# A change to a kernel

A Trainium2 kernel in raw Bass for eight cores. Each change is traced through the code before it is run; then its result is given, and at the end why.

## The inputs

From the reference program:

~~~python
kernel_name = 'mk_conv_seq_d4_conv_nchw512_r4_8c0bff'
~~~

The reference program's inputs, by name, type and shape, before any split over the cores:

~~~text
x: float32 [16, 128, 16, 16]
L0_conv_lpu_w: float32 [128, 1, 3, 3]
L0_conv_qkv_w: float32 [384, 128]
L0_conv_out_w: float32 [128, 128]
L0_conv_cpb_w1: float32 [128, 2]
L0_conv_cpb_w2: float32 [16, 128]
L0_conv_logits_scale: float32 [16, 1, 1]
L0_conv_gamma1: float32 [128]
L0_conv_beta1: float32 [128]
L0_conv_gamma2: float32 [128]
L0_conv_beta2: float32 [128]
L0_conv_pw1_w: float32 [512, 128]
L0_conv_dw_w: float32 [512, 1, 3, 3]
L0_conv_pw2_w: float32 [128, 512]
L0_conv_sr_scale: float32 []
L0_conv_sr_bias: float32 []
L0_conv_rs1: float32 [128]
L0_conv_rs2: float32 [128]
L1_conv_w1s: float32 [32, 128, 1, 1]
L1_conv_w1a: float32 [32, 32, 1, 1]
L1_conv_w2s: float32 [32, 32, 3, 3]
L1_conv_w2a: float32 [32, 32, 3, 3]
L1_conv_w3s: float32 [128, 32, 1, 1]
L1_conv_w3a: float32 [128, 128, 1, 1]
L1_conv_g1: float32 [32]
L1_conv_b1: float32 [32]
L1_conv_m1: float32 [32]
L1_conv_v1: float32 [32]
L1_conv_g2: float32 [32]
L1_conv_b2: float32 [32]
L1_conv_m2: float32 [32]
L1_conv_v2: float32 [32]
L1_conv_g3: float32 [128]
L1_conv_b3: float32 [128]
L1_conv_m3: float32 [128]
L1_conv_v3: float32 [128]
L2_conv_q1_w: float32 [64, 128]
L2_conv_q1_b: float32 [64]
L2_conv_bn1_g: float32 [64]
L2_conv_bn1_b: float32 [64]
L2_conv_bn1_m: float32 [64]
L2_conv_bn1_v: float32 [64]
L2_conv_q2_w: float32 [32, 64]
L2_conv_q2_b: float32 [32]
L2_conv_bn2_g: float32 [32]
L2_conv_bn2_b: float32 [32]
L2_conv_bn2_m: float32 [32]
L2_conv_bn2_v: float32 [32]
L2_conv_p1_w: float32 [64, 64]
L2_conv_p1_b: float32 [64]
L2_conv_fus_w: float32 [128, 128, 3, 3]
L2_conv_fus_b: float32 [128]
L2_conv_bn3_g: float32 [128]
L2_conv_bn3_b: float32 [128]
L2_conv_bn3_m: float32 [128]
L2_conv_bn3_v: float32 [128]
L2_conv_gamma: float32 [1]
L3_conv_Wq: float32 [128, 128]
L3_conv_bq: float32 [128]
L3_conv_Wk: float32 [128, 128]
L3_conv_bk: float32 [128]
L3_conv_Wv: float32 [128, 128]
L3_conv_bv: float32 [128]
L3_conv_Wo: float32 [128, 128]
L3_conv_bo: float32 [128]
~~~

## The kernel

This version passes the check below. Parts that the changes do not touch are left out, as marked.

~~~python
import math
from contextlib import ExitStack
import numpy as np
import concourse.bass as bass
from concourse import mybir
F32 = mybir.dt.float32
BF16 = mybir.dt.bfloat16
I32 = mybir.dt.int32
ALU = mybir.AluOpType
ACT = mybir.ActivationFunctionType
AX = mybir.AxisListType
CORES = 8
IMAGES, C, H, W = 16, 128, 16, 16
B = IMAGES // CORES
PX = H * W
NPX = B * PX
PH, PW = H + 2, W + 2
TAPS, CENTRE = 9, 4
NH, HD = 16, 8
WS, SHIFT = 8, 4
WT = WS * WS
HG = 4
RG = NH // HG
# ... lines 24 to 35 stand in the diff
P1 = 32
GR = 4
OS = P1 // GR
C2, C4 = C // 2, C // 4
TXW = C2 + C + C4
EW = C + C4
KX = 3
LN_EPS, BN_EPS, NORM_MIN = 8e-8, 1e-5, 1e-12
ROOT2 = float(np.float32(math.sqrt(2.0)))
PAR = ["lpu"] * TAPS + ["g1", "b1", "g2", "b2", "rs1", "rs2", "srs", "srb", "ls"] \
    + ["v"] * 6 + ["g"] * 6 + ["m"] * 6 + ["b"] * 6 + ["cb"] * 6 + ["p1b", "gamma", "bq", "bk", "bo", "bv"]
# ... lines 47 to 50 left out
ACT_OUT = {o for i, o in enumerate(P1 * j + k for k in range(P1) for j in range(GR)) if i * 13 % 32 < 13}
# ... lines 52 to 60 left out
class Chain:
    def __init__(self, eng, sem):
        self.eng, self.sem, self.n = eng, sem, 0
    def mark(self, ins):
        self.n += 1
        ins.then_inc(self.sem, 1)
        return self.n
    def wait(self, n=None):
        self.eng.wait_ge(self.sem, self.n if n is None else n)
    def link(self, ins):
        self.mark(ins)
        self.wait()
def build(nc, dram, out):
    ctx = ExitStack()
    with ctx:
        def sb(name, shape, dt=F32):
            return ctx.enter_context(nc.sbuf_tensor(name, shape, dt))
        def sem(name):
            return ctx.enter_context(nc.semaphore(name))
# ... lines 80 to 86 left out
        par, ident, cw2 = part["par"], part["ident"], part["cw2"]
        wqkv, same_head, headmask, raw = (part[n] for n in ("wqkv", "same_head", "headmask", "raw"))
        wo, pw1 = part["wo"], part["pw1"]
        dwc = part["dwc"].rearrange("p (m t) -> p m t", m=HC)
# ... lines 91 to 93 left out
        q1, l3 = part["q1"], part["l3"]
# ... lines 95 to 98 left out
        ffw = sb("ffw", [C, len(DENSE[0]), TAPS, C])
        narrow = sb("narrow", [C2, KX * C4 + C2])
        q2, p1 = narrow[:, 0:KX * C4], narrow[:, KX * C4:KX * C4 + C2]
        diag = sb("diag", [C, TAPS, C])
# ... lines 103 to 108 left out
        pw2m, pw2c = sb("pw2m", [C, HC, C]), sb("pw2c", [C, HC, C])
        mag, exp2, up, raw2 = (sb(n, [C, RAWW]) for n in ("mag", "exp2", "up", "raw2"))
        shift1, shift2 = sb("shift1", [C, C]), sb("shift2", [KX * P1, KX, C])
        n1a, n2a, n3a = sb("n1a", [C, OS]), sb("n2a", [C, TAPS * OS]), sb("n3a", [C, C])
        w2_sum, half_w1, half_w2, half_w3 = sb("w2_sum", [C, OS]), sb("half_w1", [C, P1]), sb("half_w2", [C, P1]), sb("half_w3", [C, C])
        shift3_sum, half_t3 = sb("shift3_sum", [P1, 1]), sb("half_t3", [P1, C])
# ... lines 115 to 121 stand in the diff
        x1 = sb("x1", [C, B, PX + SHIFT])
        xw = sb("xw", [C, B, 2, PAIR])
        qk_sq, qk_raw = sb("qk_sq", [C, B, 2 * PX]), sb("qk_raw", [C, B, 2 * PX])
        rnorm, selt = sb("rnorm", [C, B, C]), sb("selt", [C, C])
        qn, kn = sb("qn", [C, B, PX]), sb("kn", [C, B, PX])
# ... lines 127 to 130 left out
        rsum = sb("rsum", [PAIR, B, 2 * WT])
# ... lines 132 to 134 left out
        hid = sb("hid", [C, SPARSE[-1], PH, PW])
        conv = sb("conv", [C, SPARSE[-1], H, W])
        products = sb("products", [C, B, TAPS, H, W])
        head_sums = products[:].rearrange("p b t y x -> p b (t y x)")[:, :, 0:4 * PX].rearrange("p b (s n) -> p b s n", s=2)
        h2 = sb("h2", [C, HC, B, PX])
# ... lines 140 to 151 left out
        mix = sb("mix", [C2 + 1, C2 + C4])
# ... lines 153 to 164 left out
        PB = ctx.enter_context(nc.psum_tensor("PB", [C, 8, NPX], F32))
        early_in, cpb_in, attn_in, ffn_in, dw_in, adder_in, late_in, narrow_in, tab_out, pos_in, mask_in, stored = (
            sem(n) for n in ("early_in", "cpb_in", "attn_in", "ffn_in", "dw_in", "adder_in", "late_in", "narrow_in", "tab_out", "pos_in", "mask_in", "stored"))
        x_in = [sem(f"x_in{b}") for b in range(B)]
        dve_own, act_own, pool_own = sem("dve_own"), sem("act_own"), sem("pool_own")
        zeroed, ls_dve, diag_dve, diag_act, gate_pe, gate_dve, tab_pe, tab_act, ident_pool, sd_act, halves_dve, pw2_act, pw2m_act, ffw_pool, b2_pe, b2_act, \
            wvo_pe, wvo_act, maskl_pool, zeros_pool = (sem(n) for n in (
                "zeroed", "ls_dve", "diag_dve", "diag_act", "gate_pe", "gate_dve", "tab_pe", "tab_act", "ident_pool", "sd_act", "halves_dve", "pw2_act", "pw2m_act",
                "ffw_pool", "b2_pe", "b2_act", "wvo_pe", "wvo_act", "maskl_pool", "zeros_pool"))
        ls_act, t3_act, xw_pool, raw2_dve, wide_pool, x4p_pool, py2_pool = (sem(n) for n in ("ls_act", "t3_act", "xw_pool", "raw2_dve", "wide_pool", "x4p_pool", "py2_pool"))
        pad_act, lpu_pe, x1_act, x1_dve, selt_pe, qk_pe, qk_dve, v_pe, sq_act, nrm_pe, nrm_act, rnorm_dve, rnorm_pe, kn_dve, qbd_dve, qn_dve, qbd_act, vbd_act, score_pe, top_dve, sub_pe, exp_act, \
# ... lines 176 to 183 stand in the diff
            sem(n) for n in ("c1_pe", "t1_act", "t1_dve", "acc1_pe", "parts_dve", "fold1_pe", "a1_act", "edge_dve", "c2_pe", "t2_act", "t2_dve", "acc2_pe", "fold2_pe", "a2_act",
                             "c3_pe", "t3_dve", "acc3_pe", "sum3_dve", "x4_act"))
        unit_dve, unit_act, used_dve, used_act = (sem(n) for n in ("unit_dve", "unit_act", "used_dve", "used_act"))
        q1_pe, py1_act, fold_pe, mix_dve, q2_pe, py2_act, turn_pe, tx_dve, mixed_pe, mixed_dve, mixed_act, energy_pe, eout_dve, eout_act, fine_pe, low_dve, exp2_act, \
            attn_dve, gw_pe, gw_act, fus_pe, x5_act = (sem(n) for n in (
                "q1_pe", "py1_act", "fold_pe", "mix_dve", "q2_pe", "py2_act", "turn_pe", "tx_dve", "mixed_pe", "mixed_dve", "mixed_act", "energy_pe", "eout_dve",
                "eout_act", "fine_pe", "low_dve", "exp2_act", "attn_dve", "gw_pe", "gw_act", "fus_pe", "x5_act"))
        qk3_pe, vw_pe, q3_act, k3_dve, vw_dve, score3_pe, low3_dve, exp3_act, pix_dve, turn3_pe, pt_act, pt_dve, out3_pe, res_dve = (sem(n) for n in (
            "qk3_pe", "vw_pe", "q3_act", "k3_dve", "vw_dve", "score3_pe", "low3_dve", "exp3_act", "pix_dve", "turn3_pe", "pt_act", "pt_dve", "out3_pe", "res_dve"))
        def col(name, k=0, n=C):
            return par[0:n, COL[name] + k:COL[name] + k + 1]
        def bn(ap, k, lo=0, hi=C):
            return ap[lo:hi, k:k + 1]
        def inside(t, b):
            return t[:, b, 1:1 + H, 1:1 + W]
        def shifted(t, b, tap):
            return t[:, b, tap // KX:tap // KX + H, tap % KX:tap % KX + W]
# ... lines 201 to 205 left out
        def bank(b, k):
            return PB[:, 4 * b + k]
# ... lines 208 to 215 left out
        taps = [CENTRE] + [t for t in range(TAPS) if t != CENTRE]
# ... lines 217 to 234 left out
        def _(sp):
# ... lines 236 to 244 left out
            sp.dma_start(ffw[:].rearrange("p m t o -> p (m t o)"), dram["dw"].partition_broadcast(C)).then_inc(dw_in, 16)
# ... lines 246 to 253 left out
        def _(pool):
# ... lines 255 to 259 left out
            pool.memset(mean_w, 1.0 / C).then_inc(zeroed, 1)
            pool.wait_ge(early_in, 16)
            pool.tensor_copy(ident_b[:, :], ident).then_inc(ident_pool, 1)
            pool.tensor_scalar(bias_keys[0:WT].rearrange("k p (w i) -> k (p w) i", w=2), ident[0:WT, 0:WT].unsqueeze(1).to_broadcast([WT, 4, WT]), 16.0, None, ALU.mult).then_inc(ident_pool, 1)
# ... lines 264 to 269 left out
                    pool.wait_ge(x1_dve, 1)
                for p in range(2):
                    pool.tensor_copy(xw[:, b, p].rearrange("p (w y x) -> p w y x", w=2, y=WS), window_pair(b, p)).then_inc(xw_pool, 1)
            pool.wait_ge(attn_in, 16)
            pool.wait_ge(ls_act, 1)
# ... lines 275 to 298 stand in the diff
            pool.wait_ge(x4p_pool, B)
            for b in range(B):
                pool.wait_ge(py2_act, b + 1)
                for k in range(KX):
                    if b + k:
                        pool.wait_ge(py2_pool, KX * b + k)
                    lo, at = C4 * k, 2 + PW + 1 - k
                    dst = py2[lo:lo + C4, b, at:at + H * PW].rearrange("p (y x) -> p y x", x=PW)[:, :, 0:W]
                    pool.tensor_copy(dst, rows(py2_row[lo:lo + C4, b])).then_inc(py2_pool, 1)
        @block.scalar
        def _(act):
# ... lines 310 to 314 left out
            act.activation(lscale, lscale, ACT.Exp).then_inc(ls_act, 1)
            for t in DIAG_ACT:
                act.activation(diag[:, t], ident, ACT.Copy, scale=col("lpu", t)).then_inc(diag_act, 1)
# ... lines 318 to 325 left out
            act.activation(bn_sd, par[:, COL["v"]:COL["v"] + BNS], ACT.Sqrt, bias=eps_bn).then_inc(sd_act, 1)
# ... lines 327 to 332 left out
            for b in range(B):
                act.wait_ge(qk_dve, b + 1)
                act.activation(qk_sq[:, b], qk_raw[:, b], ACT.Square).then_inc(sq_act, 1)
            act.wait_ge(nrm_pe, B)
            act.activation(rnorm[:].rearrange("p b n -> p (b n)"), PB[:, 7, 0:B * C], ACT.Sqrt).then_inc(nrm_act, 1)
            def half_masks(b):
                act.wait_ge(qn_dve, b + 1)
                for h in range(2 if b == 0 else HG):
                    act.activation(qbd[:, b, h], qn[:, b], ACT.Copy, scale=maskl[:, h:h + 1]).then_inc(qbd_act, 1)
# ... lines 342 to 346 left out
            def exps(b):
                for r in range(RG):
                    act.wait_ge(sub_pe, RG * b + r + 1)
                    act.activation(prob[:, b, r].rearrange("k p h i -> k (p h i)"), bank(b, r), ACT.Exp).then_inc(exp_act, 1)
            def residual(b):
                act.activation(res[:, b], x1[:, b, 0:PX], ACT.Identity, bias=col("b1"), scale=col("rs1")).then_inc(res_act, 1)
            def reorder(eng, b, half):
                dst = ot[:, b, (1 - half) * C:(1 - half) * C + C].rearrange("c (i p t) -> c p i t", i=4, p=2)
                return eng(dst, bank(b, 1 + half)[:, 0:C].rearrange("c (p i t) -> c p i t", p=2, i=4))
# ... lines 356 to 359 left out
            act.activation(junk, junk, ACT.Exp)
            act.wait_ge(maskl_pool, 1)
            half_masks(0)
            half_masks(1)
            act.wait_ge(x1_dve, 1)
            residual(0)
# ... lines 366 to 376 stand in the diff
            act.activation(pw2c[:], pw2m[:], ACT.Copy, scale=col("srs"))
            exps(1)
            act.wait_ge(b2_pe, 1)
            act.copy(y_bias, bank(0, 0)[:, NPX - 1:NPX]).then_inc(b2_act, 1)
            act.wait_ge(pv_pe, 2)
            reorder(act.copy, 0, 0).then_inc(ot_act, 1)
            act.activation(junk, junk, ACT.Sqrt)
            def norm1(b):
                act.wait_ge(proj_pe, b + 1)
                act.activation(ln_sq[:, b], bank(b, 3)[:, 0:PX], ACT.Square).then_inc(lsq_act, 1)
                act.wait_ge(var_pe, b + 1)
                act.activation(ln_r[:, b], bank(b, 0)[:, 0:2], ACT.Sqrt, bias=eps_ln).then_inc(sd1_act, 1)
# ... lines 389 to 409 stand in the diff
                act.wait_ge(yvar_pe, b + 1)
                act.activation(ln_r[:, b], bank(b, 1)[:, 0:2], ACT.Sqrt, bias=eps_ln).then_inc(ysd_act, 1)
                act.activation(normed[:, b], bank(b, 2)[:, 0:PX], ACT.Identity, bias=y_bias).then_inc(lnt2_act, 1)
            norm1(0)
# ... lines 414 to 439 stand in the diff
                slot = act_slot[:, i % ACT_SLOTS]
                slot = slot.rearrange("p (b y x) -> p b y x", b=B, y=H) if len(src.shape) == 4 else slot
                slot = slot.rearrange("p (b n) -> p b n", b=B) if len(src.shape) == 3 else slot
                act.activation(slot[:, 0:PX] if len(src.shape) == 2 else slot, src, ACT.Abs, bias=bias, scale=0.5).then_inc(unit_act, 1)
            def first_units(b):
                for _, os, i in layer_units(1, SCALAR, b):
                    distance(t1[:, PX * b:PX * b + PX], n1a[:, os:os + 1], i)
            def first_relu(b):
                act.wait_ge(fold1_pe, b + 1)
                act.activation(a1x[:, b, 1:1 + H], rows(PB[0:KX * P1, 4 * b + 1, 0:PX]), ACT.Relu, bias=bn(bn_bias, 0, 0, KX * P1),
                               scale=bn(bn_nscale, 0, 0, KX * P1)).then_inc(a1_act, 1)
            act.wait_ge(zeroed, 11)
            act.wait_ge(c1_pe, 1)
            act.copy(t1[:, 0:PX], bank(0, 0)[:, 0:PX]).then_inc(t1_act, 1)
# ... lines 454 to 459 stand in the diff
            act.copy(inside(t2p, 0), rows(bank(0, 2)[:, 0:PX])).then_inc(t2_act, 1)
            act.wait_ge(t1_dve, 1)
            first_units(1)
            first_relu(1)
# ... lines 464 to 467 left out
            act.activation(junk, junk, ACT.Exp)
            for b in range(B):
                act.wait_ge(fold2_pe, b + 1)
                act.activation(a2[:, b], PB[0:P1, 5 + b, 0:PX], ACT.Relu, bias=bn(bn_bias, 1, 0, P1), scale=bn(bn_nscale, 1, 0, P1)).then_inc(a2_act, 1)
# ... lines 472 to 476 left out
            for b in range(B):
                act.wait_ge(sum3_dve, b + 1)
                act.activation(x4[:, b], sum3[:, b], ACT.Relu, bias=bn(bn_bias, 2)).then_inc(x4_act, 1)
            for b in range(B):
                act.wait_ge(q1_pe, b + 1)
                act.activation(py1[0:C2, b], PB[0:C2, 4 * b, 0:PX], ACT.Relu, bias=bn(bn_bias, 3, 0, C2), scale=bn(bn_scale, 3, 0, C2)).then_inc(py1_act, 1)
            act.wait_ge(mixed_pe, 2)
            act.copy(tx[:, 1, :, 0:C2], mixed(1)[:, :, 0:C2]).then_inc(mixed_act, 1)
            act.activation(tx[:, 1, :, C2 + C:TXW], mixed(1)[:, :, C2:C2 + C4], ACT.Relu).then_inc(mixed_act, 1)
            for b in range(B):
                act.wait_ge(q2_pe, b + 1)
                act.activation(py2_row[:, b], PB[0:KX * C4, 4 * b, PX:2 * PX], ACT.Relu, bias=bn(bn_bias, 4, 0, KX * C4), scale=bn(bn_scale, 4, 0, KX * C4)).then_inc(py2_act, 1)
            act.wait_ge(energy_pe, 2)
            act.activation(e_out[:, 1], energy(1), ACT.Identity, bias=col("p1b", 0, C2)).then_inc(eout_act, 1)
            for b in range(B):
                act.wait_ge(low_dve, b + 1)
                act.activation(attn[:, b], fine(b), ACT.Exp, bias=low[:, b:b + 1], scale=-1.0, accum_out=esum[:, b:b + 1]).then_inc(exp2_act, 1)
            for b in range(B):
                act.wait_ge(gw_pe, b + 1)
                act.copy(gw[:, b], PB[0:KX * C4, 4 * b + 1, 0:KX * C]).then_inc(gw_act, 1)
            for b in range(B):
                act.wait_ge(fus_pe, b + 1)
                act.activation(x5[:, b], PB[:, 4 * b + 2, 0:PX], ACT.Relu, bias=bn(bn_bias, 5), scale=bn(bn_scale, 5)).then_inc(x5_act, 1)
            for b in range(B):
                act.wait_ge(qk3_pe, b + 1)
                act.activation(q_s[:, b], PB[:, 4 * b, 0:PX], ACT.Identity, bias=q_bias, scale=float(C) ** -0.5).then_inc(q3_act, 1)
            for b in range(B):
                act.wait_ge(low3_dve, b + 1)
                for h in range(2):
                    act.activation(pix[:, b, h], PB[:, 4 * b + 1, PX * h:PX * h + PX], ACT.Exp, bias=low3[:, b, h:h + 1], accum_out=sum4[:, b, h:h + 1]).then_inc(exp3_act, 1)
# ... lines 507 to 510 left out
        def _(dve):
            own = Chain(dve, dve_own)
            dve.wait_ge(early_in, 16)
            dve.tensor_scalar(lscale, col("ls"), math.log(100.0), None, ALU.min).then_inc(ls_dve, 1)
            dve.scalar_tensor_tensor(diag[:, CENTRE], ident, col("lpu", CENTRE), ident, ALU.mult, ALU.add).then_inc(diag_dve, 1)
            for t in range(TAPS):
                if t != CENTRE and t not in DIAG_ACT:
                    dve.tensor_scalar(diag[:, t], ident, col("lpu", t), None, ALU.mult).then_inc(diag_dve, 1)
# ... lines 519 to 524 left out
            dve.tensor_tensor(gate[:, :], gate[:, :], PB[:, 7, 0:CPB], ALU.mult).then_inc(gate_dve, 1)
            acc = rows(x1[:, 1, 0:PX])
# ... lines 527 to 540 left out
            def normalise(b):
                dve.wait_ge(rnorm_pe, 1)
                dve.wait_ge(qk_dve, b + 1)
                for k, (to, done) in enumerate(((qn, qn_dve), (kn, kn_dve))):
                    dve.tensor_tensor(by_half(to[:, b]), by_half(qk_raw[:, b, PX * k:PX * k + PX]), PB[:, 4 + 2 * k:6 + 2 * k, C * b:C * b + C], ALU.mult).then_inc(done, 1)
# ... lines 546 to 548 left out
            for h in range(2, HG):
                dve.tensor_scalar(qbd[:, 0, h], qn[:, 0], maskl[:, h:h + 1], None, ALU.mult).then_inc(qbd_dve, 1)
# ... lines 551 to 557 left out
            def signs():
                own.link(dve.tensor_scalar(mag[:, :], raw, 0.0, None, ALU.is_gt))
                own.link(dve.scalar_tensor_tensor(mag[:, :], raw, 0.0, mag[:, :], ALU.is_lt, ALU.subtract))
                dve.scalar_tensor_tensor(raw2[:, :], up[:, :], -1.0, mag[:, :], ALU.mult, ALU.mult).then_inc(raw2_dve, 1)
            def batch_norms():
                dve.wait_ge(sd_act, 1)
                own.link(dve.reciprocal(bn_t, bn_sd))
                own.mark(dve.tensor_tensor(bn_scale, par[:, COL["g"]:COL["g"] + BNS], bn_t, ALU.mult))
                own.link(dve.tensor_tensor(bn_bias, par[:, COL["cb"]:COL["cb"] + BNS], par[:, COL["m"]:COL["m"] + BNS], ALU.subtract))
                own.mark(dve.tensor_scalar(bn_nscale, bn_scale, -2.0, None, ALU.mult))
                own.link(dve.tensor_tensor(bn_bias, bn_bias, bn_scale, ALU.mult))
                own.link(dve.tensor_tensor(bn_bias, bn_bias, par[:, COL["b"]:COL["b"] + BNS], ALU.add))
            def halves():
                dve.wait_ge(adder_in, 16)
                for minus, w in ((n1a, w1a), (n2a, w2a), (n3a, w3a)):
                    own.mark(dve.tensor_scalar(minus[:, :], w, -0.5, None, ALU.mult))
                own.link(dve.tensor_reduce(w2_sum[:, :], w2a.rearrange("p (t s) -> p s t", t=TAPS), AX.X, ALU.add))
                for half_w, w in ((half_w1, w1a), (half_w2, w2_sum[:, :])):
                    own.mark(dve.tensor_tensor(half_w[:, :].rearrange("p (g s) -> p g s", g=GR), half8.rearrange("p (g s) -> p g s", g=GR),
                                               w.unsqueeze(1).to_broadcast([C, GR, OS]), ALU.mult))
                own.mark(dve.tensor_tensor(half_w3[:, :], half32, w3a, ALU.mult))
                own.link(dve.tensor_reduce(shift3_sum[:, :], raw2[0:P1, P1 + KX * P1:RAWW], AX.X, ALU.add))
                own.link(dve.tensor_scalar(half_t3[:, :], half32[0:P1], shift3_sum[:, :], None, ALU.mult))
                dve.sem_inc(halves_dve, 1)
            def maximum(b, p):
                dve.wait_ge(score_pe, b + 1)
                dve.tensor_reduce(top[:, b, p], by_head(b, p).rearrange("k r (h i) -> k i r h", h=HG), AX.XY, ALU.max, negate=True).then_inc(top_dve, 1)
            def row_sums(b):
                for s in range(2):
                    dve.wait_ge(exp_act, RG * b + 2 * s + 2)
                    by = prob[:, b].rearrange("k r p h i -> k r (p h i)")
                    own.mark(dve.tensor_tensor(head_sums[:, b, s], by[:, 2 * s], by[:, 2 * s + 1], ALU.add))
            def head_total(b):
                own.wait()
                first = head_sums[:, b, 0]
# ... lines 593 to 600 stand in the diff
                for p in pairs:
                    part = prob[:, b, :, p]
                    dve.tensor_tensor(part, part, rsum[:, b, WT * p:WT * p + WT].unsqueeze(1).unsqueeze(1).to_broadcast([PAIR, RG, HG, WT]), ALU.mult).then_inc(prob_dve, 1)
            def reorder(b):
                dve.wait_ge(pv_pe, 2 * b + 2)
                dst = ot[:, b, 0:C].rearrange("c (i p t) -> c p i t", i=4, p=2)
                dve.tensor_copy(dst, bank(b, 2)[:, 0:C].rearrange("c (p i t) -> c p i t", p=2, i=4)).then_inc(ot_dve, 1)
                dve.wait_ge(ot_dve, b + 1)
                dve.wait_ge(ot_act, b + 1)
                dve.tensor_reduce(ot_sum[:, b], ot[:, b].rearrange("c (n e) -> c e n", e=2), AX.X, ALU.add, negate=True).then_inc(mean_dve, 1)
            def norm1(b):
                dve.wait_ge(sd1_act, b + 1)
                dve.reciprocal(ln_r[:, b], ln_r[:, b]).then_inc(rec1_dve, 1)
            def norm1_end(b):
                dve.wait_ge(rep1_pe, b + 1)
                dve.wait_ge(lnt1_act, b + 1)
                own.link(dve.tensor_tensor(normed[:, b], normed[:, b], bank(b, 0)[:, 0:PX], ALU.mult))
                dve.wait_ge(res_act, b + 1)
                dve.wait_ge(zeroed, 8)
                dve.tensor_tensor(inside(x2p, b), rows(normed[:, b]), rows(res[:, b]), ALU.add).then_inc(x2_dve, 1)
            def depthwise(b, some):
                dve.wait_ge(hid_act, SPARSE[b] + len(DEPTH[b]))
                for k in some:
                    for i, m in enumerate(DEPTH[b]):
                        tap, acc = shifted(hid, SPARSE[b] + i, taps[k]), conv[:, SPARSE[b] + i]
                        if k:
                            own.wait(own.n - len(DEPTH[b]) + 1)
                        own.mark(dve.scalar_tensor_tensor(acc, tap, dwc[:, m, taps[k]:taps[k] + 1], acc if k else tap, ALU.mult, ALU.add))
                if TAPS - 1 in some:
                    own.wait()
                    for i, m in enumerate(DEPTH[b]):
                        acc = conv[:, SPARSE[b] + i]
                        dve.scalar_tensor_tensor(rows(h2[:, m, b]), acc, 0.0, acc, ALU.max, ALU.mult).then_inc(h2_dve, 1)
            def norm2(b):
                dve.wait_ge(ysd_act, b + 1)
                dve.reciprocal(ln_r[:, b], ln_r[:, b]).then_inc(rec2_dve, 1)
            def norm2_end(b):
                dve.wait_ge(rep2_pe, b + 1)
# ... lines 639 to 641 left out
                dve.scalar_tensor_tensor(x3[:, b], normed[:, b], col("g2"), res[:, b], ALU.mult, ALU.add).then_inc(x3_dve, 1)
# ... lines 643 to 651 left out
            row_sums(1)
            reorder(0)
            head_total(1)
            head_reciprocal(1)
            probabilities(1, range(0, 1))
# ... lines 657 to 681 stand in the diff
                slot = dve_slot[:, i % DVE_SLOTS]
                slot = slot.rearrange("p (b y x) -> p b y x", b=B, y=H) if len(src.shape) == 4 else slot
                dve.tensor_scalar(slot[:, 0:PX] if len(src.shape) == 2 and src.shape[-1] == PX else slot, src, w, None, ALU.max).then_inc(unit_dve, 1)
            def first_units(b):
                for _, os, i in layer_units(1, VECTOR, b):
                    distance(t1[:, PX * b:PX * b + PX], w1a[:, os:os + 1], i)
            def first_sums(b):
                dve.wait_ge(acc1_pe, b + 1)
                dve.tensor_copy(parts[:, b], bank(b, 3)[:, 0:PX]).then_inc(parts_dve, 1)
# ... lines 691 to 702 left out
            dve.tensor_copy(t1[:, PX:2 * PX], bank(1, 0)[:, 0:PX]).then_inc(t1_dve, 1)
# ... lines 704 to 708 left out
            dve.tensor_copy(inside(t2p, 1), rows(bank(1, 2)[:, 0:PX])).then_inc(t2_dve, 1)
# ... lines 710 to 723 left out
            for b in range(B):
                dve.scalar_tensor_tensor(sum3[:, b], PB[:, 3, PX * b:PX * b + PX], bn(bn_nscale, 2), x3[:, b], ALU.mult, ALU.add).then_inc(sum3_dve, 1)
            for b in range(B):
                dve.wait_ge(turn_pe, b + 1)
                dve.tensor_copy(tx[:, b, :, C2:C2 + C], PB[:, 4 * b + 1, 0:2 * C].rearrange("p (h n) -> p h n", h=2)).then_inc(tx_dve, 1)
            dve.wait_ge(mixed_pe, 1)
            dve.tensor_copy(tx[:, 0, :, 0:C2], mixed(0)[:, :, 0:C2]).then_inc(mixed_dve, 1)
            dve.tensor_scalar(tx[:, 0, :, C2 + C:TXW], mixed(0)[:, :, C2:C2 + C4], 0.0, None, ALU.max).then_inc(mixed_dve, 1)
            dve.wait_ge(energy_pe, 1)
            dve.tensor_scalar(e_out[:, 0], energy(0), col("p1b", 0, C2), None, ALU.add).then_inc(eout_dve, 1)
# ... lines 734 to 736 left out
            for b in range(B):
                dve.wait_ge(exp2_act, b + 1)
                own.link(dve.reciprocal(erec[:, b:b + 1], esum[:, b:b + 1]))
                dve.tensor_scalar(attn[:, b], attn[:, b], erec[:, b:b + 1], col("gamma"), ALU.mult, ALU.mult).then_inc(attn_dve, 1)
            for b in range(B):
                dve.wait_ge(qk3_pe, b + 1)
                dve.tensor_scalar(k_s[:, b], PB[:, 4 * b + 2, 0:PX], col("bk"), None, ALU.add).then_inc(k3_dve, 1)
# ... lines 744 to 761 left out
        def _(pe):
            mm = pe.matmul
            def keep_warm(k, count, held=False):
                for _ in range(count):
                    mm(PB[:, k], zeros[:, 0:C], zeros[:, :], start=not held, stop=not held, skip_group_check=True)
# ... lines 767 to 793 left out
            def head_norms(b):
                pe.wait_ge(sq_act, b + 1)
                for g in range(GR):
                    ins = mm(PB[P1 * g:P1 * g + P1, 7, C * b:C * b + C], same_head[:, ::HD // 2], qk_sq[:, b, C * g:C * g + C], start=True, stop=True,
                             tile_position=(0, P1 * g), skip_group_check=True)
# ... lines 799 to 806 left out
            def spread_norms():
# ... lines 808 to 810 left out
                for b in range(B):
                    for g in range(GR):
                        ins = mm(PB[:, 4 + g, C * b:C * b + C], selt[P1 * g:P1 * g + P1, :], rnorm[P1 * g:P1 * g + P1, b], start=True, stop=True,
                                 tile_position=(P1 * g, 0), skip_group_check=True)
# ... lines 815 to 829 left out
            def less_maximum(b):
                pe.wait_ge(top_dve, 2 * b + 2)
                for r in range(RG):
                    mm(bank(b, r), ident_b[:, :], top[:, b].unsqueeze(2).to_broadcast([PAIR, 2, HG, WT]), start=False, stop=False, skip_group_check=True).then_inc(sub_pe, 1)
# ... lines 834 to 844 left out
            def project(b):
                pe.wait_ge(ot_act, b + 1)
                pe.wait_ge(ot_dve, b + 1)
                for e in range(2):
                    mm(bank(b, 3)[:, C * e:C * e + C], ot[:, b, e::2], wo, start=e == 0, stop=False, skip_group_check=True)
                pe.wait_ge(mean_dve, b + 1)
                for e in range(2):
                    ins = mm(bank(b, 3)[:, C * e:C * e + C], ot_sum[:, b, e:e + 1].to_broadcast([C, C]), wo_mean[:, :], start=False, stop=e == 1, skip_group_check=True)
                ins.then_inc(proj_pe, 1)
            def variance(b, k, ready, done):
                pe.wait_ge(ready, b + 1)
                for h in range(2):
                    ins = mm(bank(b, k)[:, h:h + 1], ln_sq[:, b, C * h:C * h + C], mean_w, start=True, stop=True)
                ins.then_inc(done, 1)
            def spread(b, k, ready, done):
                pe.wait_ge(ready, b + 1)
                for h in range(2):
                    ins = mm(bank(b, k)[:, C * h:C * h + C], ln_r[:, b, h:h + 1].to_broadcast([C, C]), ident, start=True, stop=True)
                ins.then_inc(done, 1)
# ... lines 864 to 883 left out
            pe.wait_ge(pw2m_act, HC)
            for m in range(HC):
                ins = mm(bank(0, 0)[:, NPX - 1:NPX], pw2m[:, m], col("srb"), start=m == 0, stop=m == HC - 1)
            ins.then_inc(b2_pe, 1)
            keep_warm(3, 4)
            less_maximum(1)
            keep_warm(3, 3)
            attend(0, 0)
            attend(0, 1)
            keep_warm(3, 4)
            project(0)
            keep_warm(1, 3)
            variance(0, 0, lsq_act, var_pe)
            keep_warm(1, 3)
            spread(0, 0, rec1_dve, rep1_pe)
            attend(1, 0)
# ... lines 900 to 909 stand in the diff
                    ins.then_inc(dense_pe, 1)
            def second(b, some):
                pe.wait_ge(hid_act, SPARSE[b + 1])
# ... lines 913 to 950 stand in the diff
            def add(where, g, sel, src, n=NPX, at=0):
                lo, first = P1 * g, (where, g) not in started
                started.add((where, g))
                return mm(PB[lo:lo + P1, where, at:at + n], sel, src, start=first, stop=False, tile_position=(0, lo), skip_group_check=True)
            def gather(layer, b=None):
                for k, (l, tap, u, on, i) in enumerate(v for v in numbered if v[0] == layer and (b is None or v[1] == b)):
                    pe.wait_ge(unit_act if on else unit_dve, i + 1)
                    slot = act_slot[:, i % ACT_SLOTS] if on else dve_slot[:, i % DVE_SLOTS]
                    if l == 3:
                        j = u // P1
                        ins = mm(PB[P1 * j:P1 * j + P1, 3], sel32[:, P1 - 1 - u % P1:2 * P1 - 1 - u % P1], slot, start=False, stop=False,
                                 tile_position=(0, P1 * j), skip_group_check=True)
                    elif l == 2:
                        ins = add(4, k % GR, sel8[:, u], slot)
# ... lines 965 to 967 left out
            def shift_first(b):
                pe.wait_ge(x3_dve, b + 1)
                mm(bank(b, 0)[:, 0:PX], shift1[:, :], x3[:, b], start=True, stop=True).then_inc(c1_pe, 1)
            def first_layer(b):
# ... lines 972 to 975 left out
                pe.wait_ge(used_dve, sum(len(layer_units(1, VECTOR, v)) for v in range(b + 1)))
                pe.wait_ge(used_act, sum(len(layer_units(1, SCALAR, v)) for v in range(b + 1)))
                pe.sem_inc(acc1_pe, 1)
            def fold_first(b):
                pe.wait_ge(parts_dve, b + 1)
                for dx in range(KX):
                    at, src = max(0, 1 - dx), max(0, dx - 1)
                    n = W - abs(dx - 1)
                    ins = mm(rows(PB[P1 * dx:P1 * dx + P1, 4 * b + 1, 0:PX])[:, :, at:at + n], fold[:, 0:P1], rows(parts[:, b])[:, :, src:src + n], start=True, stop=True,
                             tile_position=(0, P1 * dx), skip_group_check=True)
                ins.then_inc(fold1_pe, 1)
            def shift_second(b):
                pe.wait_ge(edge_dve, 2 * b + 2)
                for dy in range(KX):
                    ins = mm(bank(b, 2)[:, 0:PX], shift2[:, dy], a1x[:, b, dy:dy + H], start=dy == 0, stop=dy == KX - 1)
                ins.then_inc(c2_pe, 1)
# ... lines 992 to 1005 stand in the diff
            keep_warm(0, 4)
            shift_second(0)
            shift_first(1)
            first_layer(1)
            for g in range(GR - 1):
                add(4, g, zeros[:, 0:P1], zeros[:, :])
            add(4, 3, half_w2[:, :], ones)
# ... lines 1013 to 1016 left out
            mm(PB[:, 3], half_w3[:, :], ones, start=True, stop=False, skip_group_check=True)
            keep_warm(0, 1)
# ... lines 1019 to 1023 left out
            pe.sem_inc(acc2_pe, 1)
# ... lines 1025 to 1030 left out
            mm(PB[:, 3], half_t3[:, :], a2[:].rearrange("p b n -> p (b n)"), start=False, stop=False, skip_group_check=True)
# ... lines 1032 to 1034 left out
            pe.sem_inc(acc3_pe, 1)
            pe.wait_ge(narrow_in, 16)
            def own_taps(b, some):
                for t in some:
                    mm(PB[:, 4 * b + 2, 0:PX], fus[:, t], shifted(x4p, b, t), start=t == 0, stop=False, skip_group_check=True)
            for b in range(B):
                pe.wait_ge(x4_act, b + 1)
                mm(PB[0:C2, 4 * b, 0:PX], q1, x4[:, b], start=True, stop=True).then_inc(q1_pe, 1)
            for b in range(B):
# ... lines 1044 to 1049 stand in the diff
                    ins = mm(mixed(b)[:, h], py1[:, b, C * h:C * h + C], mix[:, :], start=True, stop=True, skip_group_check=True)
                ins.then_inc(mixed_pe, 1)
            for b in range(B):
                mm(PB[0:KX * C4, 4 * b, PX:2 * PX], q2, py1[0:C2, b], start=True, stop=True).then_inc(q2_pe, 1)
            for b in range(B):
                pe.wait_ge(tx_dve, b + 1)
                pe.wait_ge(mixed_dve if b == 0 else mixed_act, 2)
                for h in range(2):
                    ins = mm(energy(b), tx[:, b, h, 0:C2], tx[:, b, h, C2:TXW], start=h == 0, stop=h == 1)
# ... lines 1059 to 1074 left out
            for b in range(B):
                pe.wait_ge(gw_act, b + 1)
                for dy in range(KX):
                    src = py2[:, b, 2 + PW * dy:2 + PW * dy + H * PW].rearrange("p (y x) -> p y x", x=PW)[:, :, 0:W]
                    ins = mm(PB[:, 4 * b + 2, 0:PX], gw[:, b, C * dy:C * dy + C], src, start=False, stop=dy == KX - 1, skip_group_check=True)
                ins.then_inc(fus_pe, 1)
            pe.wait_ge(wvo_act, 2)
# ... lines 1082 to 1109 left out
def layout(a):
# ... lines 1111 to 1114 left out
    l3 = lambda n: f("L3_conv_" + n)
# ... lines 1116 to 1120 left out
    one = lambda v: np.broadcast_to(np.ravel(v), (C,))
# ... lines 1122 to 1181 left out
~~~

## The check

Each version is built for the chip and then run in the instruction-level simulator with its race detector on. The run must end, and the outputs must be finite and agree with the reference within bounds. A version can fail by a data race, a semaphore race, a deadlock, NaN or inf, wrong values, a read of memory that it has not written, or a refusal by the build. The simulator fills memory that was never written with NaN and refuses most reads of bytes that still belong to an earlier tile.

## Change 1, to the kernel above

~~~diff
--- before.py
+++ after.py
@@ -24,12 +24,13 @@
 PAIR = 2 * WT
 HID = 4 * C
 HC = HID // C
-DENSE, DEPTH = ((0,), (0,)), ((1, 2), (1, 2))
+DENSE, DEPTH = ((0, 1), (0, 1)), ((2, 3), (2, 3))
 SPARSE = [0]
 for depth in DEPTH:
-    SPARSE.append(SPARSE[-1] + len(depth) + 1)
+    SPARSE.append(SPARSE[-1] + len(depth))
 DENSE_CUTS, DEPTH_CUTS = (4, 6), (5, 7)
-PRODUCT_CUT = 2
+NORM2_CUTS, SHIFT_CUT = (4, 7), 5
+SECOND = (0, 2, 3, 1)
 BIASES_FIRST = 3
 SIDE = 2 * WS - 1
 CPB = SIDE ** 2
@@ -115,7 +116,7 @@
         wvo = sb("wvo", [C, C])
         small = sb("small", [C, 64])
         bn_sd, bn_t, bn_scale, bn_bias, bn_nscale = (small[:, 6 * i:6 * i + 6] for i in range(5))
-        lscale, eps_bn, eps_ln, one, y_bias, centre3, q_bias, o_bias, junk, mean_w = (small[:, 30 + i:31 + i] for i in range(10))
+        lscale, eps_bn, eps_ln, one, y_bias, q_bias, o_bias, junk, mean_w = (small[:, 30 + i:31 + i] for i in range(9))
         maskl, pw2_mean = small[:, 40:40 + HG], small[:, 44:44 + HC]
         postab = nc.dram_tensor("postab", (WS, NH, SIDE * WS), F32, kind="Internal").ap()
         xp, x2p = sb("xp", [C, B, PH, PW]), sb("x2p", [C, B, PH, PW])
@@ -176,8 +177,8 @@
             prob_dve, pv_pe, ot_act, ot_dve, mean_dve, proj_pe = (sem(n) for n in (
                 "pad_act", "lpu_pe", "x1_act", "x1_dve", "selt_pe", "qk_pe", "qk_dve", "v_pe", "sq_act", "nrm_pe", "nrm_act", "rnorm_dve", "rnorm_pe", "kn_dve", "qbd_dve", "qn_dve", "qbd_act", "vbd_act", "score_pe",
                 "top_dve", "sub_pe", "exp_act", "prob_dve", "pv_pe", "ot_act", "ot_dve", "mean_dve", "proj_pe"))
-        lsq_act, var_pe, sd1_act, res_act, x2_dve, hid_pe, hid_act, dense_pe, prod_act, sum_pool, h2_act, h2_dve, h23_act, y_pe = (sem(n) for n in (
-            "lsq_act", "var_pe", "sd1_act", "res_act", "x2_dve", "hid_pe", "hid_act", "dense_pe", "prod_act", "sum_pool", "h2_act", "h2_dve", "h23_act", "y_pe"))
+        lsq_act, var_pe, sd1_act, res_act, x2_dve, hid_pe, hid_act, dense_pe, sums_dve, h2_act, h2_dve, y_pe = (sem(n) for n in (
+            "lsq_act", "var_pe", "sd1_act", "res_act", "x2_dve", "hid_pe", "hid_act", "dense_pe", "sums_dve", "h2_act", "h2_dve", "y_pe"))
         rec1_dve, rep1_pe, lnt1_act, rec2_dve, rep2_pe, lnt2_act = (sem(n) for n in ("rec1_dve", "rep1_pe", "lnt1_act", "rec2_dve", "rep2_pe", "lnt2_act"))
         ysq_act, yvar_pe, ysd_act, yres_act, x3_dve = (sem(n) for n in ("ysq_act", "yvar_pe", "ysd_act", "yres_act", "x3_dve"))
         c1_pe, t1_act, t1_dve, acc1_pe, parts_dve, fold1_pe, a1_act, edge_dve, c2_pe, t2_act, t2_dve, acc2_pe, fold2_pe, a2_act, c3_pe, t3_dve, acc3_pe, sum3_dve, x4_act = (
@@ -275,24 +276,23 @@
             pool.tensor_scalar(maskl, headmask, lscale, None, ALU.mult).then_inc(maskl_pool, 1)
             pool.wait_ge(ffn_in, 16)
             pool.wait_ge(dw_in, 16)
-            own.link(pool.tensor_scalar(ffw[:, :, CENTRE], ffw[:, :, CENTRE], 1.0, None, ALU.add))
-            for m in DENSE[0]:
+            own.mark(pool.tensor_scalar(ffw[:, :, CENTRE], ffw[:, :, CENTRE], 1.0, None, ALU.add))
+            def fuse(m):
                 pool.tensor_tensor(ffw[:, m], ffw[:, m], pw1[:, C * m:C * m + C].unsqueeze(1).to_broadcast([C, TAPS, C]), ALU.mult).then_inc(ffw_pool, 1)
+            pool.wait_ge(score_pe, 1)
+            own.wait()
+            fuse(0)
             pool.wait_ge(exp_act, 2)
             for t in (x2p, hid, a1x, t2p, x4p, py2):
                 pool.memset(t[:], 0.0).then_inc(zeroed, 1)
+            pool.wait_ge(sums_dve, 1)
+            fuse(1)
             pool.wait_ge(prob_dve, 2 * B)
             pool.wait_ge(raw2_dve, 1)
             pool.tensor_copy(shift1[:, :].rearrange("p (g o) -> p g o", g=GR), raw2[:, 0:P1].unsqueeze(1).to_broadcast([C, GR, P1])).then_inc(wide_pool, 1)
             for g in range(GR):
                 pool.tensor_copy(shift2[:, :, P1 * g:P1 * g + P1], raw2[0:KX * P1, P1:P1 + KX * P1].rearrange("p (t o) -> p t o", t=KX)).then_inc(wide_pool, 1)
             pool.tensor_scalar(q_bias, col("bq"), float(C) ** -0.5, None, ALU.mult).then_inc(ffw_pool, 1)
-            for b in range(B):
-                for k in range(1, TAPS):
-                    pool.wait_ge(prod_act, TAPS * b + k + 1)
-                    acc = conv[:, SPARSE[b + 1] - 1]
-                    own.link(pool.tensor_tensor(acc, products[:, b, k], acc if k > 1 else products[:, b, 0], ALU.add))
-                pool.sem_inc(sum_pool, 1)
             for b in range(B):
                 pool.wait_ge(x4_act, b + 1)
                 pool.tensor_copy(inside(x4p, b), rows(x4[:, b])).then_inc(x4p_pool, 1)
@@ -366,11 +366,10 @@
             residual(1)
             act.wait_ge(ffn_in, 16)
             act.activation(wo_mean[:, :], wo, ACT.Copy, scale=1.0 / C)
-            act.activation(centre3, dwc[:, 3, CENTRE:CENTRE + 1], ACT.Identity, bias=one).then_inc(pw2_act, 1)
             exps(0)
             for m in range(HC):
                 act.activation(pw2m[:, m], pw2[:, m], ACT.Copy, scale=-1.0 / C, accum_out=pw2_mean[:, m:m + 1]).then_inc(pw2_act, 1)
-            act.wait_ge(pw2_act, HC + 1)
+            act.wait_ge(pw2_act, HC)
             for m in range(HC):
                 act.activation(pw2m[:, m], pw2[:, m], ACT.Identity, bias=pw2_mean[:, m:m + 1]).then_inc(pw2m_act, 1)
             act.wait_ge(pw2m_act, HC)
@@ -389,21 +388,16 @@
                 act.activation(normed[:, b], bank(b, 3)[:, 0:PX], ACT.Copy, scale=col("g1")).then_inc(lnt1_act, 1)
             def hidden(b):
                 act.wait_ge(zeroed, 9)
-                for i, m in enumerate((*DEPTH[b], HC - 1)):
+                for i, m in enumerate(DEPTH[b]):
                     act.wait_ge(hid_pe, SPARSE[b] + i + 1)
                     act.copy(inside(hid, SPARSE[b] + i), rows(bank(b, m)[:, 0:PX])).then_inc(hid_act, 1)
-                act.wait_ge(hid_act, SPARSE[b + 1])
-                act.wait_ge(pw2_act, HC + 1)
-            def chunk3(b, some):
-                for k in some:
-                    t = taps[k]
-                    act.activation(products[:, b, k], shifted(hid, SPARSE[b + 1] - 1, t), ACT.Copy, scale=dwc[:, 3, t:t + 1] if k else centre3).then_inc(prod_act, 1)
             def residual2(b):
                 act.wait_ge(x2_dve, b + 1)
                 act.activation(rows(res[:, b]), inside(x2p, b), ACT.Identity, bias=col("b2"), scale=col("rs2")).then_inc(yres_act, 1)
-            def squared_relu(src, m, b, done):
-                own.link(act.activation(h2[:, m, b], src, ACT.Relu))
-                act.activation(h2[:, m, b], h2[:, m, b], ACT.Square).then_inc(done, 1)
+            def squared_relu(b, m):
+                act.wait_ge(dense_pe, sum(len(d) for d in DENSE[0:b]) + m + 1)
+                own.link(act.activation(h2[:, m, b], bank(b, m)[:, 0:PX], ACT.Relu))
+                act.activation(h2[:, m, b], h2[:, m, b], ACT.Square).then_inc(h2_act, 1)
             def norm2(b):
                 act.wait_ge(y_pe, b + 1)
                 act.activation(ln_sq[:, b], bank(b, 2)[:, 0:PX], ACT.Square, bias=y_bias).then_inc(ysq_act, 1)
@@ -414,26 +408,18 @@
             act.wait_ge(pv_pe, 4)
             reorder(act.copy, 1, 0).then_inc(ot_act, 1)
             hidden(0)
-            chunk3(0, range(0, PRODUCT_CUT))
             norm1(1)
-            chunk3(0, range(PRODUCT_CUT, TAPS))
-            act.wait_ge(dense_pe, 1)
-            squared_relu(bank(0, 0)[:, 0:PX], 0, 0, h2_act)
             residual2(0)
+            squared_relu(0, 0)
             hidden(1)
-            act.wait_ge(sum_pool, 1)
-            squared_relu(conv[:, SPARSE[1] - 1].rearrange("p y x -> p (y x)"), 3, 0, h23_act)
-            chunk3(1, range(TAPS))
-            act.wait_ge(dense_pe, 2)
-            squared_relu(bank(1, 0)[:, 0:PX], 0, 1, h2_act)
+            squared_relu(0, 1)
+            residual2(1)
             act.wait_ge(b2_act, 1)
             norm2(0)
-            residual2(1)
+            squared_relu(1, 0)
             act.wait_ge(wvo_pe, 1)
             act.copy(wvo[:, :], PB[:, 7, 0:C]).then_inc(wvo_act, 1)
             act.activation(o_bias, PB[:, 7, C:C + 1], ACT.Identity, bias=col("bo")).then_inc(wvo_act, 1)
-            act.wait_ge(sum_pool, 2)
-            squared_relu(conv[:, SPARSE[2] - 1].rearrange("p y x -> p (y x)"), 3, 1, h23_act)
             def distance(src, bias, i):
                 if i >= ACT_SLOTS:
                     act.wait_ge(used_act, i - ACT_SLOTS + 1)
@@ -454,6 +440,7 @@
             act.wait_ge(halves_dve, 1)
             act.wait_ge(t1_act, 1)
             first_units(0)
+            squared_relu(1, 1)
             norm2(1)
             first_relu(0)
             act.wait_ge(c2_pe, 1)
@@ -593,8 +580,9 @@
                 by = first.rearrange("k (p h i) -> k p h i", p=2, h=HG)
                 own.link(dve.tensor_tensor(first, first, head_sums[:, b, 1], ALU.add))
                 own.link(dve.tensor_tensor(by[:, :, 0:2], by[:, :, 0:2], by[:, :, 2:4], ALU.add))
-                own.link(dve.tensor_tensor(rsum[:, b].rearrange("k (p i) -> k p i", p=2), by[:, :, 0], by[:, :, 1], ALU.add))
+                dve.tensor_tensor(rsum[:, b].rearrange("k (p i) -> k p i", p=2), by[:, :, 0], by[:, :, 1], ALU.add).then_inc(sums_dve, 1)
             def head_reciprocal(b):
+                dve.wait_ge(sums_dve, b + 1)
                 own.link(dve.reciprocal(rsum[:, b], rsum[:, b]))
             def probabilities(b, pairs):
                 dve.wait_ge(exp_act, RG * b + RG)
@@ -657,25 +645,27 @@
             norm1(0)
             probabilities(1, range(1, 2))
             norm1_end(0)
-            signs()
             reorder(1)
-            batch_norms()
             depthwise(0, range(0, DEPTH_CUTS[0]))
             norm1(1)
             depthwise(0, range(*DEPTH_CUTS))
             norm1_end(1)
             depthwise(0, range(DEPTH_CUTS[1], TAPS))
-            depthwise(1, range(TAPS))
+            depthwise(1, range(0, NORM2_CUTS[0]))
+            signs()
+            batch_norms()
+            halves()
             norm2(0)
+            depthwise(1, range(*NORM2_CUTS))
             norm2_end(0)
+            depthwise(1, range(NORM2_CUTS[1], TAPS))
             dve.wait_ge(narrow_in, 16)
             dve.memset(py1[C2:C2 + 1], 1.0).then_inc(mix_dve, 1)
             dve.memset(mix[C2:C2 + 1, 0:C2], 0.0).then_inc(mix_dve, 1)
             dve.tensor_copy(mix[0:C2, 0:C2], p1).then_inc(mix_dve, 1)
             dve.wait_ge(fold_pe, 1)
-            dve.tensor_tensor(mix[0:C2, C2:C2 + C4], q2[:, 0:C4], PB[0:C2, 0, PX:PX + C4], ALU.mult).then_inc(mix_dve, 1)
-            dve.tensor_copy(mix[C2:C2 + 1, C2:C2 + C4], PB[C2:C2 + 1, 0, PX:PX + C4]).then_inc(mix_dve, 1)
-            halves()
+            dve.tensor_tensor(mix[0:C2, C2:C2 + C4], q2[:, 0:C4], PB[0:C2, 1, PX:PX + C4], ALU.mult).then_inc(mix_dve, 1)
+            dve.tensor_copy(mix[C2:C2 + 1, C2:C2 + C4], PB[C2:C2 + 1, 1, PX:PX + C4]).then_inc(mix_dve, 1)
             def distance(src, w, i):
                 if i >= DVE_SLOTS:
                     dve.wait_ge(used_dve, i - DVE_SLOTS + 1)
@@ -900,10 +890,10 @@
             attend(1, 1)
             def hidden(b):
                 pe.wait_ge(x2_dve, b + 1)
-                for m in (*DEPTH[b], HC - 1):
+                for m in DEPTH[b]:
                     mm(bank(b, m)[:, 0:PX], pw1[:, C * m:C * m + C], inside(x2p, b), start=True, stop=True).then_inc(hid_pe, 1)
             def dense(b, m, some):
-                pe.wait_ge(ffw_pool, len(DENSE[0]))
+                pe.wait_ge(ffw_pool, m + 1)
                 for t in some:
                     ins = mm(bank(b, m)[:, 0:PX], ffw[:, m, t], shifted(x2p, b, t), start=t == 0, stop=t == TAPS - 1, skip_group_check=True)
                 if TAPS - 1 in some:
@@ -913,38 +903,11 @@
                 for m in some:
                     if m in DENSE[b]:
                         pe.wait_ge(h2_act, sum(len(d) for d in DENSE[0:b]) + m + 1)
-                    elif m in DEPTH[b]:
+                    else:
                         pe.wait_ge(h2_dve, sum(len(d) for d in DEPTH[0:b + 1]))
-                    else:
-                        pe.wait_ge(h23_act, b + 1)
-                    ins = mm(bank(b, 2)[:, 0:PX], pw2c[:, m], h2[:, m, b], start=m == 0, stop=m == HC - 1)
-                if HC - 1 in some:
+                    ins = mm(bank(b, 2)[:, 0:PX], pw2c[:, m], h2[:, m, b], start=m == SECOND[0], stop=m == SECOND[-1])
+                if SECOND[-1] in some:
                     ins.then_inc(y_pe, 1)
-            hidden(0)
-            keep_warm(0, 1)
-            project(1)
-            dense(0, 0, range(0, DENSE_CUTS[0]))
-            variance(1, 0, lsq_act, var_pe)
-            dense(0, 0, range(*DENSE_CUTS))
-            spread(1, 0, rec1_dve, rep1_pe)
-            dense(0, 0, range(DENSE_CUTS[1], TAPS))
-            hidden(1)
-            dense(1, 0, range(TAPS))
-            keep_warm(2, 3)
-            pe.wait_ge(hid_act, SPARSE[1])
-            chunks = range(HC)
-            second(0, chunks)
-            variance(0, 1, ysq_act, yvar_pe)
-            spread(0, 1, rec2_dve, rep2_pe)
-            mm(PB[0:C2, 0, PX:PX + C4], bn(bn_scale, 4, 0, C4).to_broadcast([C4, C2]), ident[0:C4, 0:C4], start=True, stop=True, tile_position=(0, 0))
-            mm(PB[C2:C2 + P1, 0, PX:PX + C4], bn(bn_bias, 4, 0, C4).to_broadcast([C4, P1]), ident[0:C4, 0:C4], start=True, stop=True, tile_position=(0, C2),
-               skip_group_check=True).then_inc(fold_pe, 1)
-            pe.wait_ge(late_in, 16)
-            pe.wait_ge(hid_act, SPARSE[2])
-            mm(PB[:, 7, 0:C], l3[:, 2 * C:3 * C], l3[:, 3 * C:4 * C], start=True, stop=True)
-            mm(PB[:, 7, C:C + 1], l3[:, 3 * C:4 * C], col("bv"), start=True, stop=True).then_inc(wvo_pe, 1)
-            pe.wait_ge(wvo_act, 2)
-            second(1, chunks[0:-1])
             shift3 = raw2[0:P1, P1 + KX * P1:RAWW]
             ones = one.to_broadcast([C, NPX])
             started = set()
@@ -992,14 +955,39 @@
             def second_sums(b):
                 for t in range(TAPS):
                     add(4, t % GR, half8, t2p[:, b, t // KX:t // KX + H, t % KX:t % KX + W], PX, PX * b)
+            hidden(0)
+            keep_warm(0, 1)
+            project(1)
+            dense(0, 0, range(0, DENSE_CUTS[0]))
+            variance(1, 0, lsq_act, var_pe)
+            dense(0, 0, range(*DENSE_CUTS))
+            spread(1, 0, rec1_dve, rep1_pe)
+            dense(0, 0, range(DENSE_CUTS[1], TAPS))
+            hidden(1)
+            dense(0, 1, range(TAPS))
+            dense(1, 0, range(0, NORM2_CUTS[0]))
+            second(0, SECOND)
+            dense(1, 0, range(*NORM2_CUTS))
+            variance(0, 1, ysq_act, yvar_pe)
+            dense(1, 0, range(NORM2_CUTS[1], TAPS))
+            spread(0, 1, rec2_dve, rep2_pe)
+            mm(PB[0:C2, 1, PX:PX + C4], bn(bn_scale, 4, 0, C4).to_broadcast([C4, C2]), ident[0:C4, 0:C4], start=True, stop=True, tile_position=(0, 0))
+            mm(PB[C2:C2 + P1, 1, PX:PX + C4], bn(bn_bias, 4, 0, C4).to_broadcast([C4, P1]), ident[0:C4, 0:C4], start=True, stop=True, tile_position=(0, C2),
+               skip_group_check=True).then_inc(fold_pe, 1)
+            pe.wait_ge(late_in, 16)
+            pe.wait_ge(hid_act, SPARSE[2])
+            mm(PB[:, 7, 0:C], l3[:, 2 * C:3 * C], l3[:, 3 * C:4 * C], start=True, stop=True)
+            mm(PB[:, 7, C:C + 1], l3[:, 3 * C:4 * C], col("bv"), start=True, stop=True).then_inc(wvo_pe, 1)
+            dense(1, 1, range(0, SHIFT_CUT))
             pe.wait_ge(wide_pool, 1 + GR)
-            pe.wait_ge(b2_act, 1)
-            pe.wait_ge(mix_dve, 5)
             shift_first(0)
-            second(1, chunks[-1:])
+            dense(1, 1, range(SHIFT_CUT, TAPS))
             pe.wait_ge(halves_dve, 1)
             pe.wait_ge(adder_in, 16)
+            pe.wait_ge(b2_act, 1)
             first_layer(0)
+            pe.wait_ge(wvo_act, 2)
+            second(1, SECOND)
             variance(1, 1, ysq_act, yvar_pe)
             fold_first(0)
             spread(1, 1, rec2_dve, rep2_pe)
@@ -1044,6 +1032,7 @@
                 for h in range(2):
                     ins = pe.transpose(PB[:, 4 * b + 1, C * h:C * h + C], x4[:, b, C * h:C * h + C], ident)
                 ins.then_inc(turn_pe, 1)
+            pe.wait_ge(mix_dve, 5)
             for b in range(B):
                 pe.wait_ge(py1_act, b + 1)
                 for h in range(2):
~~~

### Trace

1. Hunks in order.
 - Constants: `DENSE`=(0,1), `DEPTH`=(2,3), `SPARSE` becomes [0,2,4]; new `NORM2_CUTS`, `SHIFT_CUT`, `SECOND`.
 - `small`: `centre3` is removed, so nine columns 30..38.
 - Semaphores: `prod_act`, `sum_pool` and `h23_act` leave, `sums_dve` arrives.
 - Pool: `fuse(0)` and `fuse(1)` are split around the memsets, and the chunk-3 adder is gone.
 - ACT: the `centre3` write and `chunk3` are gone, the `pw2_act` count changes, and `squared_relu(b, m)` is reordered.
 - DVE: `head_total` signals `sums_dve`; `signs`, `batch_norms` and `halves` move between pieces of `depthwise(1)`; the fold is read from bank 1.
 - PE: the schedule block moves below the helper definitions; `dense(b,1)` uses banks 1 and 5; the fold matmuls target bank 1; the `mix_dve` wait moves late.

2. Space and shapes. `ffw` grows by 9·128·4 = 4608 bytes. `hid` shrinks by 2·324·4 = 2592 and `conv` by 2·256·4 = 2048. The net is 32 bytes less. The DMA into `ffw` needs `dram["dw"]` to hold two chunks; its layout is left out, so nothing is claimed there.

3. Do the hidden chunks still count correctly? PE `hidden(0)` raises `hid_pe` to 1 and 2, and `hidden(1)` to 3 and 4. ACT waits for `SPARSE[b] + i + 1`, which gives 1, 2, 3, 4, and fills `hid` 0..3. `depthwise(0)` waits for `hid_act` 2 and `depthwise(1)` for 4. These agree.

4. `dense_pe` and `h2_act`. PE finishes dense (0,0), (0,1), (1,0), (1,1) for 1..4. ACT waits in the order (0,0)=1, (0,1)=2, (1,0)=3, (1,1)=4. `second(0)` takes m=0 at `h2_act` 1, m=2 and m=3 at `h2_dve` 2, and m=1 at `h2_act` 2. `second(1)` wants 3, then `h2_dve` 4, then 4. `start` falls on m=0 and `stop` on m=1, matching `SECOND`'s first and last entries.

5. `own.wait(own.n - len(DEPTH[b]) + 1)` in `depthwise`. With n marks before k=0, the two accumulators get n+1 and n+2. At k=1, i=0 waits for n+1 and then marks n+3; i=1 waits for n+2. Across a cut, `batch_norms` and `halves` only raise `own.n`, and both end in a `link`, so the wait asks for no less than it must. The read-after-write is covered.

6. `rsum`: `head_total(b)` now increments `sums_dve` in place of a link, and `head_reciprocal(b)` waits for `sums_dve, b + 1`. For b=1 that is 2, met only by the second total. Pool's wait for 1 is met by total 0, which needs no late Pool work.

7. `ffw_pool`: fuse(0)=1, fuse(1)=2, `q_bias`=3. `dense` waits for `m + 1`. The reader of `q_bias` is in left-out lines, so its count cannot be checked. `own.wait()` before `fuse(0)` covers the centre add.

8. `pw2_act` now reaches exactly `HC`, and the printed wait is `HC`. The `hidden` wait for `HC + 1` is gone. No printed wait remains on a removed semaphore.

9. Is there a cycle? DVE reaches `signs` after `depthwise(1, 0:4)`, needing `hid_act` 4 and so PE `hidden(1)`, which does not wait for `wide_pool`. `norm2(0)` on DVE needs `ysd_act` 1, hence `y_pe` 1, hence `h2_dve` 2, all earlier. PE `shift_first(0)` waits for `wide_pool` 5, which follows `raw2_dve`; DVE raises that without PE's later work. ACT's `squared_relu(1,1)` follows `first_units(0)`, and PE `second(1)` follows `first_layer(0)`. No cycle is found.

10. `batch_norms` is later now: does PE read `bn_scale` too early? `spread(0, 1, rec2_dve, ...)` precedes the fold matmuls, and `rec2_dve` is raised by DVE `norm2(0)` after `batch_norms` ended in a link. That read is ordered. `halves` reads `raw2` after `batch_norms`' links, which complete behind `signs` on the strict FIFO.

11. Bank reuse by `dense(0,1)`: bank 1 was last read by ACT `reorder(0)`, covered by `ot_act`. `variance(0,1)` overwrites bank 1 after `ysq_act` 1, which follows `squared_relu(0,1)`. For image 1, bank 5 follows the same pattern with `ysq_act` 2.

12. Fold in bank 1. PE issues `spread(0, 1, rec2_dve, rep2_pe)`, writing `bank(0, 1)[:, 0:256]`. The very next instructions are `mm(PB[0:C2, 1, PX:PX + C4], ...)` and `mm(PB[C2:C2 + P1, 1, PX:PX + C4], ...)`. `bank(0, 1)` is `PB[:, 1]`, the same 2 KiB bank. Who reads the spread result? DVE `norm2_end(0)` begins `dve.wait_ge(rep2_pe, b + 1)`; the reading line is in the left-out three, but the replicated reciprocals exist nowhere else. `rep2_pe` is raised by the spread's last matmul, so DVE may read bank 1, all quadrants, from then on.

13. Does any wait hold the fold matmuls back until that read ends? PE waits for nothing between the spread and the fold; the next wait is `late_in`, after them. DVE waits for `fold_pe` only after `norm2_end(0)`, so the read is not behind the fold either. The columns are disjoint (0:256 against 256:288), but the Trainium skill's page on PSUM says a TensorE write and a VectorE read of one bank and quadrant collide whichever columns they touch. Quadrants 0 to 2 are shared. Before the change the fold went to bank 0 and the spread to bank 1, so this pair did not meet.

14. By timing DVE first runs `depthwise(1, range(4, 7))`, so the short fold matmuls may finish early; that is no ordering.

15. Later readers of bank 1: the `mix` reads precede `first_sums(0)` on DVE, and `fold_first(0)` waits for `parts_dve` 1, so that rewrite is ordered. The `mix` contents are guarded by the new `pe.wait_ge(mix_dve, 5)`. `shift_first(0)` in bank 0 follows ACT's read through `h2_act`. Bank 7 for `wvo` waits for `hid_act` 4. These hold.

16. Weighing. Counts, accumulations and schedule hold where printed. The one fault is the unordered PE fold write against DVE's read of the spread in bank 1, a PSUM bank conflict. The remaining doubt is whether the detector judges it by ordering or by actual overlap. The forecast is a data race.

Verdict before the run: it fails with a data race (chance of passing: 36 in 100).

### Result

The version failed with a data race.

~~~text
PsumBankConflict: PSUM bank conflict (core 0): DVE READ(PB) and the earlier PE WRITE(PB) both use PSUM bank 1, partitions 0-31, and nothing orders them: the earlier instruction is PE instruction #322 and engine DVE is only synchronized with PE instructions through #321.
Prior Instruction I-1501 :  PE Matmult out=[dt.float32@PB_set+768:[[4096, 64], [1, 32]]] in=[dt.float32@early_pack_set+54:[[198, 32], [1, 32]], dt.float32@small_set+16:[[64, 32], [0, 64]]] start_tensor_calc=True stop_tensor_calc=True tile_size=(32, 64) tile_position=(0, 0) 
Current Instruction I-745 : DVE TensorTensor wait:S[lnt2_act]>=1 out=[dt.float32@normed_set:[[512, 128], [1, 256]]] in=[dt.float32@normed_set:[[512, 128], [1, 256]], dt.float32@PB_set+512:[[4096, 128], [1, 256]]] op=AluOpType.mult  update:S[dve_own]++1
~~~

## Trying a fix

Steps 12 and 13 already found this: PE instruction #322 is the `mm(PB[0:C2, 1, PX:PX + C4], ...)` write; DVE, in `norm2_end(0)` reading PB+512, is ordered only through #321, the spread. The repair must order the fold after `x3_dve` 1, which `shift_first(0)` already awaits.

~~~diff
--- before.py
+++ after.py
@@ -972,7 +972,4 @@
             dense(1, 0, range(NORM2_CUTS[1], TAPS))
             spread(0, 1, rec2_dve, rep2_pe)
-            mm(PB[0:C2, 1, PX:PX + C4], bn(bn_scale, 4, 0, C4).to_broadcast([C4, C2]), ident[0:C4, 0:C4], start=True, stop=True, tile_position=(0, 0))
-            mm(PB[C2:C2 + P1, 1, PX:PX + C4], bn(bn_bias, 4, 0, C4).to_broadcast([C4, P1]), ident[0:C4, 0:C4], start=True, stop=True, tile_position=(0, C2),
-               skip_group_check=True).then_inc(fold_pe, 1)
             pe.wait_ge(late_in, 16)
             pe.wait_ge(hid_act, SPARSE[2])
@@ -982,4 +979,7 @@
             pe.wait_ge(wide_pool, 1 + GR)
             shift_first(0)
+            mm(PB[0:C2, 1, PX:PX + C4], bn(bn_scale, 4, 0, C4).to_broadcast([C4, C2]), ident[0:C4, 0:C4], start=True, stop=True, tile_position=(0, 0))
+            mm(PB[C2:C2 + P1, 1, PX:PX + C4], bn(bn_bias, 4, 0, C4).to_broadcast([C4, P1]), ident[0:C4, 0:C4], start=True, stop=True, tile_position=(0, C2),
+               skip_group_check=True).then_inc(fold_pe, 1)
             dense(1, 1, range(SHIFT_CUT, TAPS))
             pe.wait_ge(halves_dve, 1)
~~~

`shift_first(0)` waits for `x3_dve` 1, which DVE raises after reading bank 1, so the fold write is ordered behind that read. DVE raises it before its own `fold_pe` wait, so no cycle arises, and `raw2_dve` is earlier too. `fold_first(0)` still rewrites bank 1 only after `parts_dve` 1. No count or byte changes. The risk left is a second fault in the large reordering, perhaps slot aliasing in left-out lines; a pass is likely. Chance of passing: 85 in 100.

The patched version passed the check.

The run confirms that ordering the fold behind `x3_dve` 1 is enough for the check; the patched version was not run on a chip. The patch cures the fault and keeps the fold in bank 1. It gives up the fold's early place: DVE's `fold_pe` wait, and the `mix` writes behind it, now also depend on `late_in`, `wide_pool` 5 and the first part of `dense(1, 1)`. The try said that the repair must use `x3_dve` 1, which is too strict: any order that puts the fold writes behind the end of that read removes this fault, and so does a bank whose other accesses are all ordered against the fold.

## Why change 1 failed

The deciding rule is in the Trainium skill's PSUM page and in the message: two engines that access one bank and quadrant at the same time collide even at disjoint columns, and the checker asks for an order between them. In the passing kernel the fold stood in bank 0 and the spread in bank 1.

On a chip an overlap raises `PSUM_COLLISION` and spoils the read. Whether the short matmuls end before DVE finishes its three depthwise taps is not run, so only timing would spare it.

The trace in hindsight. Steps 12 and 13 decided it, and they hold. One side remark is false: step 7 says that the reader of `q_bias` is in left-out lines, but ACT's `act.activation(q_s[:, b], ..., bias=q_bias, ...)` is printed. The verdict did not rest on it.

Step 12 rested on left-out lines for the reading instruction; I-745 now shows it. Step 16's doubt is settled: the checker complains that nothing orders the pair, with no overlap needed. The `dw` layout of step 2 and the ordering of the `q_bias` read in step 7 stay unprinted; the repair does not touch either, and the patched version passes.

To carry over. When a change moves a matmul output into another PSUM bank, find every other engine that may be accessing the quadrants of that bank that the matmul writes, even at other columns, and check that each such access is ordered, for example because the semaphore releasing that engine is raised by the moved matmul or a later matmul, or because the matmul waits for a semaphore raised by the access itself or by a later compute instruction of the same engine.
